# A change to a kernel

A Trainium2 kernel in raw Bass. Each change is traced through the code before it is run; then its result is given, and at the end why.

## The inputs

From the reference program:

~~~python
kernel_name = 'mk_gnn_resnorm_d1_gnn_r8_36cd62'
_drawn_inputs = setup_inputs
def setup_inputs(seed: int=0):
    np.random.seed(seed)
    _w = jnp.asarray
    def _rec_inputs():
        import jax
        import jax.numpy as jnp
        _gk = jax.random.key(seed)
        x = -0.000202 + 1 * jax.random.normal(jax.random.fold_in(_gk, 1), (12500, 128), jnp.float32)
        _s = jax.random.randint(jax.random.fold_in(_gk, 2), (100000,), 0, 12500, jnp.int32)
        _d = jax.random.randint(jax.random.fold_in(_gk, 3), (100000,), 0, 12500, jnp.int32)
        _loop = jnp.arange(12500, dtype=jnp.int32)
        src = jnp.concatenate([_s, _d, _loop])
        dst = jnp.concatenate([_d, _s, _loop])
        _o = jnp.argsort(dst, stable=True)
        src = src[_o]
        dst = dst[_o]
        edge_attr_128 = -4.21973e-05 + 0.999841 * jax.random.normal(jax.random.fold_in(_gk, 11), (212500, 128), jnp.float32)
        return (x, src, dst, edge_attr_128)
    x, src, dst, edge_attr_128 = _rec_inputs()
    def _L0_gnn_setup():
        import jax, jax.numpy as jnp
        import numpy as np
        NUM_HEADS = 8
        BN_EPS = 1e-05
        ATTN_EPS = 1e-06
        key = jax.random.key(seed)
        N, E, D = (6250, 75000, 128)
        ks = jax.random.split(key, 7)
        s = 1.0 / np.sqrt(D).astype(np.float32)
        return {'x': jax.random.normal(ks[0], (N, D), jnp.float32), 'edge_attr': jax.random.normal(ks[1], (E, D), jnp.float32), 'WQ': jax.random.normal(ks[2], (D, D), jnp.float32) * s, 'WK': jax.random.normal(ks[3], (D, D), jnp.float32) * s, 'WV': jax.random.normal(ks[4], (D, D), jnp.float32) * s, 'WE': jax.random.normal(ks[5], (D, D), jnp.float32) * s, 'bn_gamma': jnp.ones((D,), jnp.float32), 'bn_beta': jnp.zeros((D,), jnp.float32), 'edge_index': jax.random.randint(ks[6], (2, E), 0, N, dtype=jnp.int32)}
    _L0_gnn_all = _L0_gnn_setup()
    _L0_gnn_in = {k: v for k, v in _L0_gnn_all.items() if k in ('WQ', 'WK', 'WV', 'WE', 'bn_gamma', 'bn_beta')}
    del _L0_gnn_all
    return {'x': x, 'src': src, 'dst': dst, 'edge_attr_128': edge_attr_128, 'L0_gnn_WQ': _L0_gnn_in['WQ'], 'L0_gnn_WK': _L0_gnn_in['WK'], 'L0_gnn_WV': _L0_gnn_in['WV'], 'L0_gnn_WE': _L0_gnn_in['WE'], 'L0_gnn_bn_gamma': _L0_gnn_in['bn_gamma'], 'L0_gnn_bn_beta': _L0_gnn_in['bn_beta']}
def setup_inputs(seed=0):
    import zlib
    import numpy as np
    out = dict(_drawn_inputs(seed))
    spreads = {'L0_gnn_bn_gamma': (1.0, 0.2), 'L0_gnn_bn_beta': (0.0, 0.1)}
    factors = {}
    for name, (base, spread) in spreads.items():
        noise = np.random.default_rng([zlib.crc32(name.encode()), seed]).standard_normal(out[name].shape)
        drawn = base * np.exp(spread * noise) if base else spread * noise
        out[name] = jnp.asarray(drawn.astype(out[name].dtype))
    for name, factor in factors.items():
        out[name] = (out[name] * factor).astype(out[name].dtype)
    return out
~~~

## The kernel

This version passes the check below. Parts that the changes do not touch are left out, as marked.

~~~python
P = 128
HEADS = 8
TILES = 4
EG = P * TILES
WIN = 42
PARTS = 3
ROWS = WIN * PARTS
SLOTS = 16
EARS = 8
# ... lines 10 to 19 stand in the diff
LAG = 5
SHIFT = 8
REACH = 640
HALF = 128
FAR = -(1 << 20)
E_REAL = 212500
BN_EPS = 1e-5
ATTN_EPS = 1e-6
LN_EPS = 1e-5
def build(nc, x, xT, src, dst, dst_rows, first, first_tiles, edgeT, wq, wk, wv, we, gamma, beta, out):
# ... lines 30 to 37 left out
    N, D = out.shape
# ... lines 39 to 42 left out
    DH = D // HEADS
    KV = 2 * D
    TURNS = NG // SLOTS
    LAST_TILES = -(-(E - (NG - 1) * EG) // P)
    CHUNKS = -(-N // NB)
# ... lines 48 to 52 left out
    PIECE = TILES * KV
    ROOM0 = SLOTS - LIFT
    PIECES = -(-N // PIECE)
    LOADS = [(0, 512), (512, 1024), (1024, 2048), (2048, 4096), (4096, 6144), (6144, 8192), (8192, 10240), (10240, N)]
    assert D == P and SLOTS % EARS == 0 and EARS % QUAD == 0 and NG % SLOTS == 0 and ROWS <= P and NT == src.shape[1] and LASTB <= NB and (N - (CHUNKS - 1) * NB) % TILES == 0
    assert REACH + WIN <= 2 * BLK and NX == (TURNS + 1) * BLK and 0 < PIECES - LIFT < ROOM0 - 1 and LASTB % TILES == 0
    with ExitStack() as ctx:
# ... lines 60 to 65 left out
        kv_rows = nc.dram_tensor("kv_rows", (N, KV), F32).ap()
        q_rows = nc.dram_tensor("q_rows", (NX, PARTS * D), BF16).ap()
        q_parts = q_rows.rearrange("n (k d) -> (n k) d", k=PARTS)
        rel_rows = nc.dram_tensor("rel_rows", (NG, EG), BF16).ap()
        z_far = nc.dram_tensor("z_far", (HEADS, N), F32).ap()
        spare_ps = bank("spare_ps")
        qe_ps = [bank(f"qe_ps{b}") for b in range(2)]
        eh_ps = [bank(f"eh_ps{b}") for b in range(2)]
        agg_ps = [bank(f"agg_ps{b}") for b in range(2)]
        aux_ps = bank("aux_ps")
        msg_ps = [agg_ps[b][:, 0:WIN] for b in range(2)]
# ... lines 77 to 83 stand in the diff
        q_ps = [aux_ps, spare_ps]
        yT_ps = [spare_ps] + qe_ps + eh_ps + agg_ps + [aux_ps]
        acc = sb("acc", [P, NPAD])
        ring = sb("ring", [P, SLOTS * PIECE])
        kv = ring[:, :].rearrange("p (s j d) -> p s j d", s=SLOTS, j=TILES)
        ea = sb("ea", [P, EARS, EG])
        src_t = sb("src_t", [P, NT], I32)
        rel_t = sb("rel_t", [P, NT])
        dst_t = rel_t[:, :].bitcast(I32)
        first_t = sb("first_t", [P, NG], I32)
        ident = sb("ident", [P, P])
# ... lines 95 to 99 left out
        sel0 = sb("sel0", [2 * HEADS, HEADS])
        w_kv = sb("w_kv", [P, KV])
# ... lines 102 to 115 left out
        ssum = sb("ssum", [P, TILES * HEADS])
        sclip = sb("sclip", [P, 2, TILES * HEADS])
        score = sb("score", [P, 4, TILES * HEADS])
        xq = sb("xq", [P, BLK])
        q_st = sb("q_st", [P, 2, TILES, PARTS, D], BF16)
        q_rest = sb("q_rest", [P, TILES, D])
        z_live = sb("z_live", [P, ZW])
        xs = sb("xs", [P, NB])
        z_eps = sb("z_eps", [P, TILES * HEADS])
        z_rec = sb("z_rec", [P, TILES * HEADS])
        z_wide = sb("z_wide", [P, TILES * HEADS, DH])
# ... lines 127 to 131 left out
        xT_early = acc
        low, both = (ea[:, k:k + 4, :].rearrange("p s e -> p (s e)")[:, 0:NT] for k in (0, 4))
        ZP = 80
        zeros = ea[0:ZP, 0:3, :].rearrange("p s e -> p (s e)")[:, 0:HEADS * N // ZP]
# ... lines 136 to 138 left out
        KVB = 8
        TP = NT // P
        dst_r = sb("dst_r", [P, NT], I32)[:, :]
        rel_r = rel_wide[:, :, :].rearrange("p s e -> p (s e)")[:, 0:NT]
        first_r, low_r, high_r, mid_r = (sb(f"{k}_r", [P, TP], I32) for k in ("first", "low", "high", "mid"))
        turn_r, lag_r, end_r = (sb(f"{k}_r", [P, TP]) for k in ("turn", "lag", "end"))
        steps_i = xq[:, BLK - WIN:BLK].bitcast(I32)
        steps = xq[:, BLK - 2 * WIN:BLK - WIN]
        tile_i = xq[:, 0:TP * TURNS].bitcast(I32)
        raw = sb("raw", [P, RAWS, EG])
        more_raw = onehot[:, :, :, :].rearrange("p s j w -> p (s j w)")[:, 0:(KVB - ROOM0 - RAWS) * EG].rearrange("p (s e) -> p s e", e=EG)
# ... lines 150 to 155 stand in the diff
        y_sum = ea[:, 4:8, :]
        y_sq = [z_wide[:, :, :].rearrange("p q d -> p (q d)"), kq[:, :, :].rearrange("p j d -> p (j d)")]
        BANKS = len(yT_ps)
        PAIRS = TURNS // 2
        o_rows = ring[:, (ROOM0 - 2) * PIECE:ROOM0 * PIECE].rearrange("p (s j d) -> p s j d", s=4, j=TILES)
        ident_zero = sem("ident_zero")
        consts_made = sem("consts_made")
        consts_cast = sem("consts_cast")
# ... lines 164 to 169 left out
        proj_ready = sem("proj_ready")
        proj_low = sem("proj_low")
        proj_high = sem("proj_high")
        kv_stored = [sem(f"kv_stored{s}") for s in range(KVB)]
# ... lines 174 to 182 left out
        xq_landed = sem("xq_landed")
        q_ready = sem("q_ready")
        q_hi = sem("q_hi")
        q_rem = sem("q_rem")
        q_mid = sem("q_mid")
        q_lo = sem("q_lo")
        q_stored = sem("q_stored")
        ea_landed = [sem(f"ea_landed{s}") for s in range(EARS // QUAD)]
        win_landed = [sem(f"win_landed{s}") for s in range(EARS)]
        kv_landed = [sem(f"kv_landed{s}") for s in range(SLOTS)]
        lift_turned = sem("lift_turned")
        lift_copied = sem("lift_copied")
# ... lines 195 to 217 left out
        z_moved = sem("z_moved")
# ... lines 219 to 248 left out
        st_z = ring[0:HEADS, HEAD * PIECE:HEAD * PIECE + NPAD]
# ... lines 250 to 262 left out
        def strays(eng, before, group_body, after, count_of=NG):
# ... lines 264 to 272 left out
        def room_of(s):
            return (s + ROOM0) % SLOTS
        def raw_of(g, j):
            room = room_of(g)
            if room >= KVB:
                return kv[:, room, j, 0:D]
            return raw[:, g, j * D:(j + 1) * D] if g < RAWS else more_raw[:, g - RAWS, j * D:(j + 1) * D]
        def late(lo, hi):
            cut = LIFT * PIECE
# ... lines 282 to 286 left out
        def twice(turn, s):
            return turn * (SLOTS // EARS) + s // EARS + 1
# ... lines 289 to 293 left out
        def stores_into(s):
            return 16 * sum(len(pieces_of(nodes_of(c))) for c in range(s, CHUNKS, KVB))
# ... lines 296 to 307 left out
        def _(sp):
            sp.dma_start(src_t[:, 0:LIFT * TILES], src[:, 0:LIFT * TILES]).then_inc(idx_landed[0], 16)
            for k, w in enumerate((wk, wv)):
                sp.dma_start(w_kv[:, k * D:(k + 1) * D], w).then_inc(w_landed, 16)
            for k, (lo, hi) in enumerate(LOADS):
                sp.dma_start(xT_early[:, lo:hi], xT[:, lo:hi]).then_inc(x_landed[k], 16)
# ... lines 314 to 326 left out
            soon = (LIFT + SOON) * TILES
            sp.dma_start(src_t[:, LIFT * TILES:soon], src[:, LIFT * TILES:soon]).then_inc(idx_landed[1], 16)
            sp.dma_start(gam[:, :], gamma.rearrange("(d a) -> d a", a=1)).then_inc(gb_landed, 16)
            sp.dma_start(bet[:, :], beta.rearrange("(d a) -> d a", a=1)).then_inc(gb_landed, 16)
            def q_block(n0):
                return q_rows[ds(n0, BLK), :].rearrange("(p j) d -> p j d", j=TILES)
            for c in range(CHUNKS):
                s, parts = c % KVB, nodes_of(c)
                sp.wait_ge(proj_low, c + 1)
# ... lines 336 to 344 stand in the diff
            sp.dma_start(src_t[:, soon:NT], src[:, soon:NT]).then_inc(idx_landed[2], 16)
            def stray_loads(quad):
                for k in range(QUAD):
                    g = quad * QUAD + k
                    sp.wait_ge(st_begun, g + 1)
                    sp.dma_start(st_ea, edgeT[ds(quad, 1), :, k * EG:(k + 1) * EG].rearrange("a d e -> (a d) e")).then_inc(st_loaded, 16)
                    for to, ends in ((st_src, src), (st_dst, dst)):
                        sp.dma_start(to[:, :], ends[:, ds(g * TILES, TILES)]).then_inc(st_loaded, 16)
# ... lines 353 to 359 left out
            def load_places(t, u):
                _, s, n = group(t, u)
                half = s // QUAD % (EARS // QUAD)
# ... lines 363 to 365 left out
                sp.dma_start(rel_wide[:, half, :], four).then_inc(rel_landed[half], 16)
            def load_edges(t, u, quad):
                _, s, n = group(t, u)
                half = s // QUAD % (EARS // QUAD)
                if not early(n, EARS):
                    sp.wait_ge(eh_ready, n - EARS + QUAD)
                four = ea[:, half * QUAD:(half + 1) * QUAD, :].rearrange("p s e -> p (s e)")
                sp.dma_start(four, edgeT[ds(quad, 1), :, :].rearrange("a d e -> (a d) e")).then_inc(ea_landed[half], 16)
# ... lines 374 to 379 left out
            def load_finished_z(t, n0, size):
                sp.wait_ge(z_turned, t)
                sp.dma_start(z_live[HEADS:2 * HEADS, 0:size], z_far[:, ds(n0, size)]).then_inc(fin_z, 16)
            def load_finished_x(t, n0, size):
                sp.wait_ge(h_done, t)
                sp.dma_start(xs[:, 0:size], xT[:, ds(n0, size)]).then_inc(fin_x, 16)
            def edge_turn(t):
                turn = t if isinstance(t, int) else None
# ... lines 388 to 396 stand in the diff
                        load_finished_z(t, t * BLK - BLK, BLK)
                    if u % QUAD == 0:
# ... lines 399 to 405 stand in the diff
            edge_turn(0)
            sp.wait_ge(z_zeroed, 16)
            with sp.Fori(1, TURNS - 1) as t:
                edge_turn(t)
            edge_turn(TURNS - 1)
            for u in range(PIECES):
                if u == 0:
                    load_finished_z(TURNS, (TURNS - 1) * BLK, LASTB)
# ... lines 414 to 418 left out
            for k in range(TURNS):
                s, size = k % 4, size_of(k)
                sp.wait_ge(o_done, k + 1)
                rows = out[k * BLK:k * BLK + size, :].rearrange("(p j) d -> p j d", j=TILES)
                for lo, hi in out_pieces(k):
                    sp.dma_start(rows[lo:hi], o_rows[lo:hi, s]).then_inc(out_stored[s], 16)
# ... lines 425 to 427 left out
        def _(pool):
            nc.gpsimd.memset(ident[:, :], 0.0).then_inc(ident_zero, 1)
            nc.gpsimd.memset(zeros, 0.0).then_inc(zeros_made, 1)
            pool.wait_ge(ident_zero, 1)
            nc.gpsimd.affine_select(out=ident[:, :], in_=ident[:, :], compare_op=ALU.not_equal, fill=1.0, base=0,
# ... lines 433 to 437 left out
            def stray_gathers(g):
# ... lines 439 to 441 left out
                for j in range(TILES):
                    for rows, ends, to in ((kv_rows, st_src, st_kv), (x, st_safe, st_x)):
                        pool.indirect_dma_start(
                            out=to[:, j, :], out_offset=None, in_=rows,
                            in_offset=bass.IndirectOffsetOnAxis(ap=ends[:, j:j + 1], axis=0),
                        ).then_inc(st_gathered, 16)
            def lift(g, landed):
                for j in range(TILES):
                    pool.indirect_dma_start(
                        out=raw_of(g, j), out_offset=None, in_=x,
                        in_offset=bass.IndirectOffsetOnAxis(ap=src_t[:, g * TILES + j:g * TILES + j + 1], axis=0),
                    ).then_inc(landed, 16)
            def strays_over():
                pool.wait_ge(st_begun, NG + 1)
                pool.wait_ge(st_stored, 16)
                for g in range(LIFT):
                    lift(g, st_gathered)
            pool.wait_ge(idx_landed[0], 16)
            for g in range(LIFT):
                if g >= 2:
                    pool.wait_ge(proj_high, PACE[g - 2])
                if room_of(g) == SLOTS - 2:
                    pool.wait_ge(setup_step, 5)
                lift(g, kv_landed[room_of(g)])
            pool.wait_ge(rel_made, 1)
            nc.gpsimd.memset(z_live[0:HEADS, :], 0.0).then_inc(z_moved, 1)
            for s in range(KVB):
                pool.wait_ge(kv_stored[s], stores_into(s))
            def gather(n):
# ... lines 471 to 478 stand in the diff
                    pool.wait_ge(agg_ready, n - SLOTS + 1)
                for j in range(tiles_of(n)):
                    pool.indirect_dma_start(
                        out=kv[:, s, j, :], out_offset=None, in_=kv_rows,
                        in_offset=bass.IndirectOffsetOnAxis(ap=src_t[:, n * TILES + j:n * TILES + j + 1], axis=0),
                    ).then_inc(kv_landed[s], 16)
            for n in range(LIFT, LIFT + HEAD):
                gather(n)
            strays(pool, lambda: None, stray_gathers, strays_over)
            for n in range(LIFT + HEAD, NG):
                gather(n)
            for k in range(TURNS):
# ... lines 491 to 497 left out
                cut = min(max(LIFT * PIECE - k * BLK, 0), size)
# ... lines 499 to 504 left out
        def _(act):
            def highest(k, b, q, parts):
                act.wait_ge(q_ready, k + 1)
                whole = q[0:parts, :].rearrange("p (j d) -> p j d", j=TILES)
                nc.scalar.copy(q_st[0:parts, b, :, 0, :], whole).then_inc(q_hi, 1)
            def middle(k, b, rest, parts):
                act.wait_ge(q_rem, k + 1)
                nc.scalar.copy(q_st[0:parts, b, :, 1, :], rest[0:parts]).then_inc(q_mid, 1)
            QP = BLK // TILES
            for c in range(CHUNKS):
                parts = nodes_of(c)
                act.wait_ge(proj_ready, 2 * c + 1)
                if c >= KVB:
                    act.wait_ge(kv_stored[c % KVB], 16 * (c // KVB))
                rows = kv[0:parts, c % KVB, 0:2, :].rearrange("p j d -> p (j d)")
                nc.scalar.copy(rows, proj_ps[c % 3][0][0:parts, :]).then_inc(proj_low, 1)
                if c == 1:
                    for k in range(2):
                        highest(k, k, q_ps[k], QP)
# ... lines 524 to 529 stand in the diff
                act.wait_ge(st_clip, g + 1)
                nc.scalar.activation(score[:, 0, :], sclip[:, 1, :], ACT.Exp).then_inc(st_exp, 1)
                act.wait_ge(st_added, (g + 1) * SWEEP)
            strays(act, lambda: None, stray_activations, lambda: act.wait_ge(st_stored, 16))
            act.wait_ge(st_begun, 1)
            def place(t, u, k):
                turn, s, n = group(t, u, k)
                half = s // QUAD % (EARS // QUAD)
                if s % QUAD == 0:
                    act.wait_ge(rel_landed[half], 16 * twice(turn, s))
                if not early(n, 4):
                    act.wait_ge(qe_ready, n - 3)
                nc.scalar.activation(ohT[:, s % 4, :], rel_wide[0:ROWS, half, s % QUAD * EG:(s % QUAD + 1) * EG], ACT.Square, bias=minus_w[0:ROWS, :]).then_inc(ohT_squared, 1)
                act.wait_ge(ohT_squared, n + 1)
                nc.scalar.activation(ohT[:, s % 4, :], ohT[:, s % 4, :], ACT.Relu, scale=-1.0, bias=ones[0:ROWS, :]).then_inc(ohT_made, 1)
            def exponent(t, u):
                _, s, n = group(t, u)
                act.wait_ge(clip_done, n + 1)
                sums = tiles_of(n) * HEADS
                nc.scalar.activation(score_ps[s % 2][:, 0:sums], sclip[:, s % 2, 0:sums], ACT.Exp).then_inc(exp_done, 1)
                if not early(n, 4):
                    act.wait_ge(agg_ready, n - 3)
                nc.scalar.activation(score[:, s % 4, 0:sums], sclip[:, s % 2, 0:sums], ACT.Exp).then_inc(score_kept, 1)
            def z_shift(t, parts):
                act.wait_ge(z_turned, t + 1)
                nc.scalar.activation(z_eps[0:parts, :], zT_ps[0:parts, :], ACT.Identity, bias=eps_attn[0:parts, :]).then_inc(z_shifted, 1)
            def z_spread(t, parts):
# ... lines 557 to 568 stand in the diff
                            middle(t + 2, 0, q_rest, QP)
                    if turn != 0:
                        if u == 9:
                            z_shift(t, QP)
                        if u == 11:
# ... lines 574 to 593 stand in the diff
                place(0, u, 0)
            edge_turn(0)
            with act.Fori(1, TURNS - 1) as t:
                edge_turn(t)
            edge_turn(TURNS - 1)
            z_shift(TURNS, LASTB // TILES)
            z_spread(TURNS, LASTB // TILES)
            act.wait_ge(bn_step, 1)
            nc.scalar.activation(bn[:, 2:3], bn[:, 1:2], ACT.Sqrt, bias=eps_bn[:, :]).then_inc(bn_std, 1)
            def norm_nodes(k, blocks):
# ... lines 604 to 631 left out
        def _(pe):
            QP = BLK // TILES
            def project_q(q, rows, size):
                for j in range(TILES):
                    last = pe.matmul(q[0:size // TILES, j * D:(j + 1) * D], rows[:, j:size:TILES], w_q[:, :], start=True, stop=True)
                last.then_inc(q_ready, 1)
            pe.wait_ge(w_landed, 32)
            for c in range(CHUNKS):
                parts = nodes_of(c)
                pe.wait_ge(x_landed[load_of(c)], 16)
                for half in range(2):
                    if c >= 3:
                        pe.wait_ge((proj_low, proj_high)[half], c - 2)
                    for j in (2 * half, 2 * half + 1):
                        rows = xT_early[:, c * NB + j:c * NB + parts * TILES:TILES]
                        last = pe.matmul(proj_ps[c % 3][half][0:parts, (j % 2) * KV:(j % 2 + 1) * KV], rows, w_kv[:, :], start=True, stop=True)
                    last.then_inc(proj_ready, 1)
                if c == 1:
# ... lines 650 to 659 stand in the diff
                pe.wait_ge(st_gathered, 16 * 2 * TILES * (g + 1))
                for j in range(TILES):
                    op = pe.transpose(aux_ps[:, j * P:(j + 1) * P], st_x[:, j, :], ident[:, :])
                op.then_inc(st_turned, 1)
                for j in range(TILES):
                    pe.matmul(eh_ps[0][:, j * P:(j + 1) * P], st_ea[:, j * P:(j + 1) * P], we_sb[:, :], start=True, stop=True)
                pe.wait_ge(st_copied, g + 1)
                for j in range(TILES):
                    op = pe.matmul(eh_ps[1][:, j * P:(j + 1) * P], st_xT[:, j * P:(j + 1) * P], w_q[:, :], start=True, stop=True)
                op.then_inc(st_products, 1)
                def sweep(v):
                    pe.wait_ge(st_onehots, g * SWEEP + v + 1)
                    for j in range(TILES):
                        pe.matmul(qe_ps[0][:, 0:2 * HALF], st_kv[:, j, D:KV], st_onehot[:, j, :], start=(j == 0), stop=(j == TILES - 1))
                    for j in range(TILES):
                        op = pe.matmul(qe_ps[1][0:HEADS, 0:2 * HALF], score[:, 0, j * HEADS:(j + 1) * HEADS], st_onehot[:, j, :], start=(j == 0), stop=(j == TILES - 1))
# ... lines 676 to 678 left out
            strays(pe, lambda: None, stray_products, lambda: pe.wait_ge(st_gathered, 16 * TILES * (2 * NG + LIFT)))
# ... lines 680 to 684 left out
            def lift_turn(g):
                pe.wait_ge(kv_landed[room_of(g)], 16 * TILES)
                if g >= 2:
                    pe.wait_ge(lift_copied, g - 1)
                for j in range(TILES):
                    last = pe.transpose(lift_t[g % 2][:, j * P:(j + 1) * P], raw_of(g, j), ident[:, :])
                last.then_inc(lift_turned, 1)
            def lift_project(g):
                pe.wait_ge(lift_copied, g + 1)
                for half in range(2):
                    if g >= 2:
                        pe.wait_ge((proj_low, proj_high)[half], CHUNKS + g - 1)
                    for j in (2 * half, 2 * half + 1):
# ... lines 698 to 709 stand in the diff
                pe.wait_ge(ohT_made, n + 1)
                for j in range(tiles_of(n)):
                    last = pe.matmul(qe_ps[s % 2][:, j * P:(j + 1) * P], ohT[:, s % 4, j * P:(j + 1) * P], q_win[:, s % EARS, :], start=True, stop=True)
                last.then_inc(qe_ready, 1)
            def edge_product(t, u, k):
                turn, s, n = group(t, u, k)
                if s % QUAD == 0:
                    pe.wait_ge(ea_landed[s // QUAD % (EARS // QUAD)], 16 * twice(turn, s))
                if not early(n, 2):
                    pe.wait_ge(prod_done, n - 1)
                for j in range(tiles_of(n)):
                    last = pe.matmul(eh_ps[s % 2][:, j * P:(j + 1) * P], ea[:, s % EARS, j * P:(j + 1) * P], we_sb[:, :], start=True, stop=True)
                last.then_inc(eh_ready, 1)
            def sum_range(t, u):
# ... lines 724 to 726 left out
                for j in range(tiles_of(n)):
                    pe.matmul(msg_ps[s % 2], kv[:, room_of(s), j, D:KV], onehot[:, s % 8, j, :], start=(j == 0), stop=(j == tiles_of(n) - 1))
                for j in range(tiles_of(n)):
                    last = pe.matmul(z_ps[s % 2], score[:, s % 4, j * HEADS:(j + 1) * HEADS], onehot[:, s % 8, j, :], start=(j == 0), stop=(j == tiles_of(n) - 1))
                last.then_inc(agg_ready, 1)
            def turn_z(t, added, parts):
                pe.wait_ge(fin_z, 16 * t)
                pe.wait_ge(agg_added, added)
                for j in range(TILES):
                    to = zT_ps[0:parts, j * HEADS:(j + 1) * HEADS]
                    last = pe.matmul(to, z_live[0:2 * HEADS, j * parts:(j + 1) * parts], sel0[:, :], start=True, stop=True)
                last.then_inc(z_turned, 1)
            def turn_back(t, parts):
                pe.wait_ge(zw_done, t)
                for j in range(TILES):
                    quarter = z_wide[0:parts, j * HEADS:(j + 1) * HEADS, :].rearrange("p h d -> p (h d)")
                    last = pe.transpose(aux_ps[:, j * parts:(j + 1) * parts], quarter, ident[0:parts, 0:parts])
                last.then_inc(rT_turned, 1)
            def edge_turn(t):
# ... lines 746 to 753 stand in the diff
                            turn_z(t, t * SLOTS + LAG, QP)
                        if u == 12:
# ... lines 756 to 764 stand in the diff
                for _ in range(count):
                    pe.matmul(spare_ps[:, 0:D], ohT[:, 0, 0:P], q_win[:, 0, :], start=True, stop=True)
            for u in range(2):
                edge_product(0, u, 0)
                spread_q(0, u, 0)
            edge_turn(0)
            with pe.Fori(1, TURNS - 1) as t:
                edge_turn(t)
# ... lines 773 to 775 left out
            for k in range(TURNS):
# ... lines 777 to 780 left out
                for j in range(TILES):
                    last = pe.matmul(yT_ps[k % BANKS][0:size // TILES, j * P:(j + 1) * P], y_sum[:, s, j * (size // TILES):(j + 1) * (size // TILES)], centre[:, :], start=True, stop=True)
                last.then_inc(yT_ready, 1)
        @block.vector
        def _(dve):
            QP = BLK // TILES
# ... lines 787 to 791 left out
            nc.vector.tensor_scalar(centre[:, :], ident[:, :], -1.0 / D, None, ALU.add)
            nc.vector.tensor_tensor(sel0[:, :], ident[0:2 * HEADS, 0:HEADS], ident[0:2 * HEADS, HEADS:2 * HEADS], ALU.add)
# ... lines 794 to 800 left out
            for k, (reached, count, lag) in enumerate(((kq, turn_r, 0), (q_rest, lag_r, (SLOTS - LAG) * TILES))):
# ... lines 802 to 812 left out
            def remainder(k, b, q, rest, parts):
                dve.wait_ge(q_hi, k + 1)
                whole = q[0:parts, :].rearrange("p (j d) -> p j d", j=TILES)
                nc.vector.tensor_tensor(rest[0:parts], whole, q_st[0:parts, b, :, 0, :], ALU.subtract).then_inc(q_rem, 1)
            def lowest(k, b, rest, parts):
                dve.wait_ge(q_mid, k + 1)
                nc.vector.tensor_tensor(q_st[0:parts, b, :, 2, :], rest[0:parts], q_st[0:parts, b, :, 1, :], ALU.subtract).then_inc(q_lo, 1)
            def clear(c):
                hi = c * NB + nodes_of(c) * TILES if c < CHUNKS - 1 else NPAD
                nc.vector.memset(acc[:, c * NB:hi], 0.0).then_inc(acc_clear, 1)
            for c in range(CHUNKS):
                parts = nodes_of(c)
                dve.wait_ge(proj_ready, 2 * c + 2)
                if c >= KVB:
                    dve.wait_ge(kv_stored[c % KVB], 16 * (c // KVB))
                rows = kv[0:parts, c % KVB, 2:4, :].rearrange("p j d -> p (j d)")
                nc.vector.tensor_copy(rows, proj_ps[c % 3][1][0:parts, :]).then_inc(proj_high, 1)
                if c == 2:
                    remainder(0, 0, q_ps[0], q_rest, QP)
                    remainder(1, 1, q_ps[1], kq, QP)
# ... lines 833 to 841 stand in the diff
                    nc.vector.tensor_scalar(hi_i, base_i[:, SLOTS:SLOTS + NG], float(REACH), float(N - WIN), ALU.add, ALU.min).then_inc(setup_step, 1)
                    nc.vector.tensor_tensor(mid_i, first_t[:, :], base_i[:, SLOTS - LAG:SLOTS - LAG + NG], ALU.max).then_inc(setup_step, 1)
                if c == 8:
                    dve.wait_ge(setup_step, 4)
                    nc.vector.tensor_tensor(first_t[:, :], mid_i, hi_i, ALU.min).then_inc(setup_step, 1)
                if c == 10:
                    dve.wait_ge(setup_step, 5)
                    wide = first_t[:, :].unsqueeze(2).to_broadcast([P, NG, TILES])
# ... lines 850 to 868 left out
            clear(CHUNKS - 2)
            clear(CHUNKS - 1)
# ... lines 871 to 876 left out
            dve.wait_ge(acc_clear, CHUNKS)
            def weigh(v_room, room, done):
                v = v_room.rearrange("p j (h d) -> p j h d", d=DH)
                tiles = v_room.shape[1]
                wide = room.rearrange("p (j h) -> p j h", j=tiles).unsqueeze(3).to_broadcast([P, tiles, HEADS, DH])
                nc.vector.tensor_tensor(v, v, wide, ALU.mult).then_inc(done, 1)
            def stray_clear():
                for s in range(KVB):
                    dve.wait_ge(kv_stored[s], stores_into(s))
                for g in range(LIFT):
                    dve.wait_ge(kv_landed[room_of(g)], 16 * TILES)
                nc.vector.memset(st_z, 0.0).then_inc(st_cleared, 1)
                dve.wait_ge(st_cleared, 1)
            def stray_sums(g):
# ... lines 891 to 917 left out
                weigh(st_kv[:, :, D:KV], score[:, 0, :], st_keyed)
                def sweep(v):
# ... lines 920 to 922 left out
                    for half, key in enumerate((st_key, st_key_hi)):
                        op = nc.vector.tensor_tensor(st_onehot[:, :, half * HALF:(half + 1) * HALF], places,
# ... lines 925 to 927 left out
                    for sums, part in ((acc, qe_ps[0]), (st_z, qe_ps[1][0:HEADS])):
# ... lines 929 to 951 left out
            def add_range(t, u, k, node):
                turn, s, n = group(t, u, k)
# ... lines 954 to 956 left out
                place = nc.s_assert_within(node - turn * BLK + (BLK if s < SHIFT else 0), 0, ZW - WIN,
                                           skip_runtime_bounds_check_because="first was bounded on the chip to the blocks of its turn")
                nodes, heads = acc[:, ds(node, WIN)], z_live[0:HEADS, ds(place, WIN)]
                nc.vector.tensor_tensor(nodes, nodes, msg_ps[s % 2], ALU.add)
                nc.vector.tensor_tensor(heads, heads, z_ps[s % 2], ALU.add).then_inc(agg_added, 1)
            def none(width):
                return zero_ps.to_broadcast([HEADS, width])
            def move_z(t):
                dve.wait_ge(agg_added, t * SLOTS + SHIFT)
                dve.wait_ge(z_turned, t + 1)
                nc.vector.tensor_tensor(z_live[0:HEADS, 0:BLK], z_live[0:HEADS, BLK:2 * BLK], none(BLK), ALU.add).then_inc(z_moved, 1)
                dve.wait_ge(z_moved, 3 * t + 3)
                nc.vector.tensor_tensor(z_live[0:HEADS, BLK:ZW - BLK], z_live[0:HEADS, 2 * BLK:ZW], none(ZW - 2 * BLK), ALU.add).then_inc(z_moved, 1)
                dve.wait_ge(z_moved, 3 * t + 4)
                nc.vector.memset(z_live[0:HEADS, ZW - BLK:ZW], 0.0).then_inc(z_moved, 1)
                dve.wait_ge(z_moved, 3 * t + 5)
            def z_reciprocal(t, parts):
                dve.wait_ge(z_shifted, t)
                nc.vector.reciprocal(z_rec[0:parts, :], z_eps[0:parts, :]).then_inc(zr_done, 1)
            def attend(t, n0, size):
                dve.wait_ge(rT_turned, t)
                m = acc[:, ds(n0, size)]
                nc.vector.tensor_tensor(m, m, aux_ps[:, 0:size], ALU.mult).then_inc(att_done, 1)
            def add_x(t, n0, size):
                dve.wait_ge(fin_x, 16 * t)
                dve.wait_ge(att_done, t)
                h = acc[:, ds(n0, size)]
                nc.vector.tensor_tensor(h, h, xs[:, 0:size], ALU.add).then_inc(h_done, 1)
# ... lines 985 to 990 stand in the diff
                for u in range(SLOTS):
                    go, s, n = group(t, u)
                    b = s % 2
                    room = room_of(s)
                    if early(n, LIFT):
                        dve.wait_ge(proj_low, CHUNKS + n + 1)
                        dve.wait_ge(proj_high, CHUNKS + n + 1)
                    else:
                        dve.wait_ge(kv_landed[room], 16 * (TILES * go + tiles_of(n)))
                    dve.wait_ge(qe_ready, n + 1)
                    tiles = tiles_of(n)
                    rows = kq[:, 0:tiles, :]
                    qe = qe_ps[b][:, 0:tiles * D].rearrange("p (j d) -> p j d", j=tiles)
                    nc.vector.tensor_tensor(rows, kv[:, room, 0:tiles, 0:D], qe, ALU.mult).then_inc(kq_done, 1)
# ... lines 1005 to 1009 left out
                    nc.vector.tensor_tensor(rows, rows, eh, ALU.mult).then_inc(prod_done, 1)
                    dve.wait_ge(prod_done, n + 1)
                    sums = tiles * HEADS
                    nc.vector.tensor_reduce(ssum[:, 0:sums], rows.rearrange("p j (h d) -> p (j h) d", d=DH), AX.X, ALU.add).then_inc(ssum_done, 1)
                    dve.wait_ge(ssum_done, n + 1)
                    nc.vector.tensor_scalar(sclip[:, b, 0:sums], ssum[:, 0:sums], -5.0, 5.0, ALU.max, ALU.min).then_inc(clip_done, 1)
                    if not early(n, 2):
                        add_range(t, u, -2, node)
                    if u + 3 < left:
# ... lines 1019 to 1025 stand in the diff
                            lowest(t + 2, 0, q_rest, QP)
                    if u == SHIFT + 1:
                        move_z(t)
                    if turn != 0:
                        if u == 10:
                            z_reciprocal(t, QP)
                        if u == 14:
                            attend(t, t * BLK - BLK, BLK)
                        if u == 15:
# ... lines 1035 to 1047 stand in the diff
                one_hot(0, u, 0, 0)
            edge_turn(0)
            with dve.Fori(1, TURNS - 1) as t:
                edge_turn(t)
            edge_turn(TURNS - 1)
            for u in (SLOTS - 2, SLOTS - 1):
                add_range(TURNS - 1, u, 0, range_of(TURNS - 1, u, 0))
            dve.wait_ge(agg_added, NG)
            z_reciprocal(TURNS, LASTB // TILES)
            attend(TURNS, (TURNS - 1) * BLK, LASTB)
# ... lines 1058 to 1070 left out
            def y_variance(k):
                i, half, parts = k // 2, k % 2 * TILES, size_of(k) // TILES
                dve.wait_ge(ysq_done, k + 1)
                nc.vector.tensor_reduce(ysq[0:parts, i % 2, half:half + TILES], y_sq[k % 2][0:parts, :].rearrange("p (j d) -> p j d", j=TILES), AX.X, ALU.add).then_inc(yvar_done, 1)
# ... lines 1075 to 1077 left out
            def normalise(k):
                i, half, s, parts = k // 2, k % 2 * TILES, k % 4, size_of(k) // TILES
# ... lines 1080 to 1082 left out
                wide = yrec[0:parts, i % 2, half:half + TILES].unsqueeze(2).to_broadcast([parts, TILES, D])
# ... lines 1084 to 1132 left out
~~~

## The check

Each version is built for the chip and then run in the instruction-level simulator with its race detector on. The run must end, and the outputs must be finite and agree with the reference within bounds. A version can fail by a data race, a semaphore race, a deadlock, NaN or inf, wrong values, a read of memory that it has not written, or a refusal by the build. The simulator fills memory that was never written with NaN and refuses most reads of bytes that still belong to an earlier tile.

## Change 1, to the kernel above

~~~diff
--- before.py
+++ after.py
@@ -10,10 +10,11 @@
 QUAD = 4
 HEAD = 1
 LIFT = 12
+AHEAD = 4
 SOON = 32
 RAWS = 2
+Q_STORES = {4: 0, 5: 1, 14: 2}
 IDLE = {13: 18, 14: 6, 15: 16}
-TURNED = {13: 3, 14: 5, 15: 8}
 PACE = (2, 3, 5, 7, 8, 10, 12, 15, 17, 19)
 NB = 512
 BLK = 480
@@ -77,7 +78,7 @@
         z_ps = [agg_ps[b][0:HEADS, 64:64 + WIN] for b in range(2)]
         zT_ps = aux_ps[:, BLK:BLK + TILES * HEADS]
         places_ps = [agg_ps[b][:, 256:256 + WIN] for b in range(2)]
-        zero_ps = spare_ps[0:HEADS, 0:1]
+        zero_ps = agg_ps[1][0:HEADS, 500:501]
         in_ps = agg_ps[0][0:1, 320:321]
         score_ps = [qe_ps[b][:, 0:TILES * HEADS] for b in range(2)]
         proj_ps = [agg_ps, qe_ps, eh_ps]
@@ -150,6 +151,8 @@
         lift_x = [xs[:, :], z_wide[:, :, :].rearrange("p q d -> p (q d)")]
         lift_t = [spare_ps, aux_ps]
         lift_ps = [qe_ps, eh_ps]
+        late_t = [agg_ps[b][:, P:P + 384].rearrange("p (a c) -> p a c", c=192)[:, :, 0:P] for b in range(2)]
+        late_ps = [spare_ps, aux_ps]
         x_low = ring[:, ROOM0 * PIECE:SLOTS * PIECE]
         x_high = ring[:, 0:(PIECES - LIFT) * PIECE]
         y_one = ea[:, 0:4, :]
@@ -336,9 +339,10 @@
                 sp.wait_ge(proj_high, c + 1)
                 for lo, hi in pieces_of(parts):
                     sp.dma_start(rows_of(kv_rows, c)[lo:hi], kv[lo:hi, s, :, :]).then_inc(kv_stored[s], 16)
-                if c in (4, 5):
-                    sp.wait_ge(q_lo, c - 3)
-                    sp.dma_start(q_block((c - 4) * BLK), q_st[0:BLK // TILES, c - 4].rearrange("p j k d -> p j (k d)")).then_inc(q_stored, 16)
+                if c in Q_STORES:
+                    k = Q_STORES[c]
+                    sp.wait_ge(q_lo, k + 1)
+                    sp.dma_start(q_block(k * BLK), q_st[0:BLK // TILES, k % 2].rearrange("p j k d -> p j (k d)")).then_inc(q_stored, 16)
                 if c == 16:
                     sp.wait_ge(rel_made, 1)
                     sp.dma_start(rel_rows.rearrange("g e -> (g e)").rearrange("(p c) -> p c", p=P), rel_r).then_inc(rel_stored, 16)
@@ -388,9 +392,8 @@
                 for u in range(SLOTS):
                     if u == 0:
                         sp.wait_ge(q_stored, 16 * (t + 2) if turn != TURNS - 1 else 16 * (TURNS + 1))
-                        if turn != TURNS - 1:
-                            if turn != 0:
-                                sp.wait_ge(q_ready, t + 2)
+                        if turn not in (0, TURNS - 1):
+                            sp.wait_ge(q_ready, t + 2)
                             sp.dma_start(xq[:, :], xT[:, ds(t * BLK + 2 * BLK, BLK)]).then_inc(xq_landed, 16)
                     if u == 8 and turn != 0:
                         load_finished_x(t, t * BLK - BLK, BLK)
@@ -399,7 +402,7 @@
                         load_places(t, u)
                         load_edges(t, u, t * (SLOTS // QUAD) + u // QUAD)
                     load_range(t, u)
-                    if u == 15 and turn != TURNS - 1:
+                    if u == 15 and turn not in (0, TURNS - 1):
                         sp.wait_ge(q_lo, t + 3)
                         sp.dma_start(q_block(t * BLK + 2 * BLK), q_st[0:BLK // TILES, 0].rearrange("p j k d -> p j (k d)")).then_inc(q_stored, 16)
             sp.wait_ge(rel_stored, 16)
@@ -471,8 +474,6 @@
                 s = room_of(n % SLOTS)
                 if n == LIFT:
                     pool.wait_ge(idx_landed[1], 16)
-                if n in TURNED:
-                    pool.wait_ge(proj_high, CHUNKS + TURNED[n])
                 if n == LIFT + SOON:
                     pool.wait_ge(idx_landed[2], 16)
                 if n >= SLOTS:
@@ -524,6 +525,11 @@
                 if c == 2:
                     middle(0, 0, q_rest, QP)
                     middle(1, 1, kq, QP)
+                if c == 9:
+                    act.wait_ge(q_stored, 16)
+                    highest(2, 0, aux_ps, QP)
+                if c == 11:
+                    middle(2, 0, q_rest, QP)
             def stray_activations(g):
                 act.wait_ge(st_turned, g + 1)
                 nc.scalar.copy(st_xT, aux_ps[:, :]).then_inc(st_copied, 1)
@@ -557,12 +563,39 @@
                 act.wait_ge(zr_done, t)
                 wide = z_rec[0:parts, :].unsqueeze(2).to_broadcast([parts, TILES * HEADS, DH])
                 nc.scalar.copy(z_wide[0:parts], wide).then_inc(zw_done, 1)
+            def lift_copy(g):
+                act.wait_ge(lift_turned, g + 1)
+                if g >= 2:
+                    act.wait_ge(proj_ready, 2 * (CHUNKS + g - 1))
+                nc.scalar.copy(lift_x[g % 2], lift_t[g % 2][:, :]).then_inc(lift_copied, 1)
+            def lift_keep(g):
+                act.wait_ge(proj_ready, 2 * (CHUNKS + g) + 1)
+                if room_of(g) < KVB:
+                    act.wait_ge(kv_stored[room_of(g)], stores_into(room_of(g)))
+                rows = kv[:, room_of(g), 0:2, :].rearrange("p j d -> p (j d)")
+                nc.scalar.copy(rows, lift_ps[g % 2][0][:, :]).then_inc(proj_low, 1)
+            def late_copy(g):
+                act.wait_ge(lift_turned, g + 1)
+                act.wait_ge(proj_ready, 2 * (CHUNKS + g - 1))
+                for b in range(2):
+                    half = lift_x[g % 2][:, b * 2 * P:(b + 1) * 2 * P].rearrange("p (a c) -> p a c", c=P)
+                    last = nc.scalar.copy(half, late_t[b])
+                last.then_inc(lift_copied, 1)
+            def late_keep(g):
+                act.wait_ge(proj_ready, 2 * (CHUNKS + g) + 1)
+                rows = kv[:, room_of(g), 0:2, :].rearrange("p j d -> p (j d)")
+                nc.scalar.copy(rows, late_ps[0][:, :]).then_inc(proj_low, 1)
             def edge_turn(t):
                 turn = t if isinstance(t, int) else None
                 left = SLOTS if turn == TURNS - 1 else 2 * SLOTS
                 for u in range(SLOTS):
                     exponent(t, u)
-                    if turn != TURNS - 1:
+                    if turn == 0:
+                        if u + AHEAD < LIFT:
+                            late_copy(u + AHEAD)
+                        if AHEAD <= u + AHEAD - 1 < LIFT:
+                            late_keep(u + AHEAD - 1)
+                    if turn not in (0, TURNS - 1):
                         if u == 3:
                             highest(t + 2, 0, aux_ps, QP)
                         if u == 5:
@@ -574,20 +607,9 @@
                             z_spread(t, QP)
                     if u + 4 < left:
                         place(t, u, 4)
-            def lift_copy(g):
-                act.wait_ge(lift_turned, g + 1)
-                if g >= 2:
-                    act.wait_ge(proj_ready, 2 * (CHUNKS + g - 1))
-                nc.scalar.copy(lift_x[g % 2], lift_t[g % 2][:, :]).then_inc(lift_copied, 1)
-            def lift_keep(g):
-                act.wait_ge(proj_ready, 2 * (CHUNKS + g) + 1)
-                if room_of(g) < KVB:
-                    act.wait_ge(kv_stored[room_of(g)], stores_into(room_of(g)))
-                rows = kv[:, room_of(g), 0:2, :].rearrange("p j d -> p (j d)")
-                nc.scalar.copy(rows, lift_ps[g % 2][0][:, :]).then_inc(proj_low, 1)
             lift_copy(0)
-            for g in range(LIFT):
-                if g + 1 < LIFT:
+            for g in range(AHEAD):
+                if g + 1 < AHEAD:
                     lift_copy(g + 1)
                 lift_keep(g)
             for u in range(4):
@@ -650,10 +672,13 @@
                     pe.wait_ge(wq_scaled, 1)
                     for k in range(2):
                         project_q(q_ps[k], xT_early[:, k * BLK:(k + 1) * BLK], BLK)
+                if c == 4:
+                    pe.wait_ge(q_rem, 1)
+                    project_q(aux_ps, xT_early[:, 2 * BLK:3 * BLK], BLK)
             pe.wait_ge(proj_low, CHUNKS)
             pe.wait_ge(proj_high, CHUNKS)
             pe.wait_ge(inside_done, 1)
-            pe.wait_ge(q_rem, 2)
+            pe.wait_ge(q_rem, 3)
             pe.matmul(in_ps, ones[:, :], inside[:, :], start=True, stop=True).then_inc(inside_sum, 1)
             def stray_products(g):
                 pe.wait_ge(st_loaded, 48 * (g + 1))
@@ -698,12 +723,26 @@
                         last = pe.matmul(lift_ps[g % 2][half][:, (j % 2) * KV:(j % 2 + 1) * KV], lift_x[g % 2][:, j * P:(j + 1) * P], w_kv[:, :], start=True, stop=True)
                     last.then_inc(proj_ready, 1)
             lift_turn(0)
-            for g in range(LIFT):
-                if g + 1 < LIFT:
+            for g in range(AHEAD):
+                if g + 1 < AHEAD:
                     lift_turn(g + 1)
                 lift_project(g)
-            pe.wait_ge(proj_low, CHUNKS + LIFT)
-            pe.wait_ge(proj_high, CHUNKS + LIFT)
+            pe.wait_ge(proj_low, CHUNKS + AHEAD)
+            pe.wait_ge(proj_high, CHUNKS + AHEAD)
+            def late_turn(g):
+                pe.wait_ge(kv_landed[room_of(g)], 16 * TILES)
+                if g > AHEAD:
+                    pe.wait_ge(lift_copied, g)
+                for j in range(TILES):
+                    last = pe.transpose(late_t[j // 2][:, j % 2, :], raw_of(g, j), ident[:, :])
+                last.then_inc(lift_turned, 1)
+            def late_project(g):
+                pe.wait_ge(lift_copied, g + 1)
+                for half in range(2):
+                    pe.wait_ge((proj_low, proj_high)[half], CHUNKS + g)
+                    for j in (2 * half, 2 * half + 1):
+                        last = pe.matmul(late_ps[half][:, (j % 2) * KV:(j % 2 + 1) * KV], lift_x[g % 2][:, j * P:(j + 1) * P], w_kv[:, :], start=True, stop=True)
+                    last.then_inc(proj_ready, 1)
             def spread_q(t, u, k):
                 turn, s, n = group(t, u, k)
                 pe.wait_ge(win_landed[s % EARS], 16 * twice(turn, s))
@@ -746,8 +785,8 @@
                 turn = t if isinstance(t, int) else None
                 left = SLOTS if turn == TURNS - 1 else 2 * SLOTS
                 for u in range(SLOTS):
-                    if u == 1 and turn != TURNS - 1:
-                        pe.wait_ge(xq_landed, 16 * (t + 1))
+                    if u == 1 and turn not in (0, TURNS - 1):
+                        pe.wait_ge(xq_landed, 16 * t)
                         project_q(aux_ps, xq, BLK)
                     if turn != 0:
                         if u == 7:
@@ -756,9 +795,13 @@
                             turn_back(t, QP)
                     if u + 2 < left:
                         edge_product(t, u, 2)
+                    if turn == 0 and u + AHEAD < LIFT:
+                        late_turn(u + AHEAD)
                     sum_range(t, u)
                     if u + 2 < left:
                         spread_q(t, u, 2)
+                    if turn == 0 and u + AHEAD < LIFT:
+                        late_project(u + AHEAD)
                     if turn == TURNS - 1 and u in IDLE:
                         keep_on(IDLE[u])
             def keep_on(count):
@@ -833,9 +876,17 @@
                 if c == 3:
                     lowest(0, 0, q_rest, QP)
                     lowest(1, 1, kq, QP)
-                if c >= 2:
-                    if c == 2:
-                        dve.wait_ge(q_ready, 2)
+                if c == 10:
+                    remainder(2, 0, aux_ps, q_rest, QP)
+                if c == 12:
+                    lowest(2, 0, q_rest, QP)
+                if c == 2:
+                    dve.wait_ge(q_ready, 2)
+                if c == 6:
+                    dve.wait_ge(q_ready, 3)
+                    clear(1)
+                    clear(2)
+                if c == 2 or c >= 5:
                     clear(c - 2)
                 if c == 7:
                     dve.wait_ge(ends_landed, 32)
@@ -985,6 +1036,10 @@
             def measure(t, n0, size):
                 dve.wait_ge(h_done, t + 1)
                 nc.vector.bn_stats(hstat[:, ds(t - 1, 1), :].rearrange("p a s -> p (a s)"), acc[:, ds(n0, size)]).then_inc(hstat_done, 1)
+            def late_keep(g):
+                dve.wait_ge(proj_ready, 2 * (CHUNKS + g) + 2)
+                rows = kv[:, room_of(g), 2:4, :].rearrange("p j d -> p (j d)")
+                nc.vector.tensor_copy(rows, late_ps[1][:, :]).then_inc(proj_high, 1)
             def edge_turn(t):
                 turn = t if isinstance(t, int) else None
                 left = SLOTS if turn == TURNS - 1 else 2 * SLOTS
@@ -1019,7 +1074,9 @@
                         one_hot(t, u, 3, b)
                     dve.wait_ge(exp_done, n + 1)
                     weigh(kv[:, room, 0:tiles, D:KV], score_ps[b][:, 0:sums], msg_done)
-                    if turn != TURNS - 1:
+                    if turn == 0 and AHEAD <= u + AHEAD - 1 < LIFT:
+                        late_keep(u + AHEAD - 1)
+                    if turn not in (0, TURNS - 1):
                         if u == 4:
                             remainder(t + 2, 0, aux_ps, q_rest, QP)
                         if u == 6:
@@ -1035,13 +1092,13 @@
                             add_x(t, t * BLK - BLK, BLK)
                         if u == 15:
                             measure(t, t * BLK - BLK, BLK)
-            for g in range(LIFT):
+            for g in range(AHEAD):
                 dve.wait_ge(proj_ready, 2 * (CHUNKS + g) + 2)
                 if room_of(g) < KVB:
                     dve.wait_ge(kv_stored[room_of(g)], stores_into(room_of(g)))
                 rows = kv[:, room_of(g), 2:4, :].rearrange("p j d -> p (j d)")
                 nc.vector.tensor_copy(rows, lift_ps[g % 2][1][:, :]).then_inc(proj_high, 1)
-            dve.wait_ge(lift_copied, LIFT)
+            dve.wait_ge(lift_copied, AHEAD)
             nc.vector.memset(zero_ps, 0.0).then_inc(z_moved, 1)
             dve.wait_ge(z_moved, 2)
             for u in range(3):
~~~

### Trace

1. Hunks in order.
   - Constants: `AHEAD = 4` and `Q_STORES` added, `TURNED` removed.
   - `zero_ps` moves from `spare_ps` to `agg_ps[1]` column 500.
   - `late_t` is added in both `agg_ps` banks, and `late_ps = [spare_ps, aux_ps]`.
   - SP stores q blocks 0, 1, 2 at c = 4, 5, 14; turn 0 neither loads xq nor stores q.
   - Pool loses its `proj_high` pacing waits.
   - ACT does `highest(2)` at c = 9 and `middle(2)` at c = 11. `late_copy` and `late_keep` run in turn 0, and the prologue lift stops at 4.
   - PE projects q block 2 into `aux_ps` at c = 4, waits `q_rem` 3, and adds `late_turn` and `late_project`.
   - DVE does `remainder(2)` at c = 10 and `lowest(2)` at c = 12, reorders the clears, and adds `late_keep`.

2. Columns. `agg_ps[b][:, 128:512]` split by 192 and cut to 128 gives columns 128-255 and 320-447. `msg_ps` uses 0-41, `z_ps` 64-105, `places_ps` 256-297, `zero_ps` 500. No bytes overlap in turn 0. `in_ps` at 320 belongs to the prologue, before the strays.

3. Raw data. `ROOM0` = 4, so groups 0-3 take rooms 4-7 and their raw rows sit in `raw` and `more_raw`. Groups 4-11 take rooms 8-15 with raw rows inside `kv`. `more_raw` lies in `onehot`, and DVE waits `lift_copied, AHEAD` before the first `one_hot`, which covers groups 2 and 3. Rooms 8-15 are never chunk rooms, so `late_keep` needs no `kv_stored` wait.

4. Does the late pipeline deadlock?
   - PE step 0: `edge_product(2)` needs `prod_done` 1; `late_turn(4)`; `sum_range(0)`; `spread_q(2)` needs `ohT_made` 3 (ACT placed 0-3 already); `late_project(4)` needs `lift_copied` 5.
   - ACT step 0: `exponent(0)`, then `late_copy(4)` with `lift_turned` 5 and `proj_ready` 2(CHUNKS+3), both reached.
   - Step 1: ACT `late_copy(5)` waits on PE `late_turn(5)`, which needs `lift_copied` 5. `late_keep(4)` on ACT and DVE needs `proj_ready` from PE step 0.
   - Middle, DVE step 4: it needs `proj_low` CHUNKS+5, given at ACT step 1.
   - Last, g = 11: turned and projected at u = 7, kept at u = 8, used at u = 11. No cycle appears.

5. Reuse in the late pipeline.
   - `lift_x[g % 2]` is rewritten after `proj_ready` 2(CHUNKS+g-1), which covers the projection of g-2.
   - `late_ps` is rewritten after `proj_low` and `proj_high` reach CHUNKS+g, which covers g-1.
   - `xs` (also `lift_x[0]`) is reloaded in turn 1 at u = 8. SP has by then waited `eh_ready` 16 for group 20's edges. PE issues that product at u = 13, behind `late_project(11)`, and its matmuls complete in program order. Closed.

6. The `zero_ps` memset against `late_turn(4)` in `agg_ps[1]`: `edge_product(2)` waits `prod_done` 1, and DVE waits `z_moved, 2` before that multiply. Ordered.

7. q block 2 in `aux_ps`. PE waits `q_rem, 1`, so block 0 has been read by ACT and DVE. `pe.wait_ge(q_rem, 3)` comes before the strays reuse the bank. `q_rest` is rewritten at c = 10, after `lowest(0)` on DVE at c = 3. On `xT_early`, which is `acc`: `dve.wait_ge(q_ready, 3)` at c = 6 precedes `clear(1)` and `clear(2)`, and block 2 covers columns 960-1439. `clear(0)` at c = 2 touches only columns 0-511. Closed.

8. q staging. `highest(2, 0, ...)` overwrites `q_st[..., 0]`, the source of the DMA storing block 0. Which line says that DMA is finished? `act.wait_ge(q_stored, 16)` at c = 9. SP issues store 0 at c = 4 and store 1 at c = 5, both with `.then_inc(q_stored, 16)`. Between them SP waits `proj_low`, `proj_high` and `q_lo`, none of which depends on store 0's completion.
   Both stores can therefore be in flight, and the semaphore can reach 16 through store 1, or through a mixture. The Trainium skill's DMA page states that completion is not FIFO per issuing engine, and that two in-flight DMAs sharing a semaphore let a wait pass before the earlier one has landed. Could ACT's wait at c = 8, `kv_stored[0]` 16, stand in? It covers chunk 0's store only, a different DMA. So the wait can be met by different increments, and the overwrite of slot 0 rests on it.

9. The second wait on that semaphore is SP at t = 0, `q_stored` ≥ 16 * 2 = 32. Before the change two stores existed by then, so 32 was the full total. Now the third store is issued at c = 14, giving a total of 48. If store 2 is issued before both others finish, 32 can be met by store 2 together with one of blocks 0 and 1, while window loads need both. Turn 1 waits 48, again a full total.
   By contrast, the printed waits elsewhere take full sums (`w_landed` 32, `st_loaded` 48 per group, 16 * TILES per room) or use a semaphore per slot (`kv_stored[s]`, `x_landed[k]`).

10. Bank sharing. In turn 0, PE at step u passes `edge_product(u+2)` on `prod_done` u+1, then transposes into both `agg_ps` banks. DVE after that same product runs `add_range(u-2)`, reading `agg_ps[u % 2]`. For u ≥ 2 nothing printed orders the two. The bytes differ but the bank and quadrants are the same, and the Trainium skill's PSUM page calls that a collision whatever the columns.
    Likewise `move_z` at u = 9 reads `agg_ps[1]` column 500 after `weigh` has released `msg_done`, so the group 9 matmuls into that bank may run beside it. `sum_range`'s own waits are left out; the finding on `late_turn` does not need them.

11. Pool. Gathers 13-15 fill rooms 1-3, whose stores are covered by the `kv_stored` waits over all KVB slots. The removed `TURNED` waits guarded no printed reader of those rooms.

12. Ranking. The earliest fault is the partial wait `q_stored, 16` at c = 9 in the prologue, with two unordered DMAs able to meet it; the wait for 32 with three stores repeats it. The bank collisions come later, in turn 0. The forecast is a semaphore race on `q_stored`, with the PSUM bank conflict as the alternative.

Verdict before the run: it fails with a semaphore race (chance of passing: 17 in 100).

### Result

The version failed with a semaphore race.

~~~text
SemaphoreRace: Activation (I-7139) waits for semaphore $144 q_stored >= 16, which can be met by SP (I-90) (incremented it to 16) and also by SP (I-95) (incremented it to 32): on hardware the wait may pass after either.
~~~

## Trying a fix

Step 8 found it. I-7139 is ACT's `act.wait_ge(q_stored, 16)` at `c == 9`; I-90 and I-95 fit the stores issued at `c = 4` and `c = 5`. Either can supply 16. The wait must take both increments, 32, before `highest(2, 0, aux_ps, QP)` overwrites slot 0.

~~~diff
--- before.py
+++ after.py
@@ -527,5 +527,5 @@
                     middle(1, 1, kq, QP)
                 if c == 9:
-                    act.wait_ge(q_stored, 16)
+                    act.wait_ge(q_stored, 32)
                     highest(2, 0, aux_ps, QP)
                 if c == 11:
~~~

Only stores 0 and 1 can precede this wait. Store 2 needs `q_lo` 3, which follows `highest(2)`, so SP's later wait for 32 is also closed by that order. No cycle arises: store 1 needs `q_lo` 2, and ACT has passed chunk 5 by then. The remaining risks are the PSUM bank sharing of step 10 and left-out scratch uses of `q_rest` or `q_st`. Chance of passing: 74 in 100.

The patched version failed with a data race.

~~~text
PsumBankConflict: PSUM bank conflict (core 0): DVE READ(agg_ps0) and the earlier PE WRITE(agg_ps0) both use PSUM bank 5, partitions 0-31, and nothing orders them: the earlier instruction is PE instruction #167 and engine DVE is only synchronized with PE instructions through #153. Two engines may not access one 2048-byte PSUM bank within the same 32-partition quadrant at the same time, reads included and whether or not their bytes overlap (here partitions 0-127 on PE and 0-127 on DVE): the bank is one single-ported RAM per partition and the hardware does not arbitrate. On trn2 the NEFF runs to completion and NRT reports TRAINIUM_NC_ERROR_TYPE_PSUM_COLLISION (NRT_EXEC_COMPLETED_WITH_ERR, code 1004), a colliding read can return corrupted data and a colliding Activation or DVE write is mostly dropped; measured for every pairing of a PE write, an Activation read or write and a DVE read or write in one block, clean across quadrants and across banks. Order the two with a semaphore wait, or put them on different banks. (neuron-cc's scheduler fences such pairs, in a pass concourse does not ru
~~~

### A second try, on top of the first

The first fault is gone; one that it hid, forecast in step 10, now shows. PE #167 writes `agg_ps0`, bank 5, while DVE reads it, synchronised only through #153; the message's tail is cut. Likely `late_turn(6)` meets `add_range` of group 0: at u = 2, `prod_done` 3 releases PE before that DVE read. The change put `late_t` there. The transposes need a bank DVE never reads meanwhile. `spare_ps` serves if they follow `proj_low` CHUNKS + g, with ACT's keep of g - 1 before its copy of g. `move_z` has the same slip: it reads `agg_ps[1]` beside group 9's matmuls. In `agg_ps[0]`, group 8 can be awaited through `agg_ready`, and group 10 needs DVE's next `weigh`.

~~~diff
--- before.py
+++ after.py
@@ -79,5 +79,5 @@
         zT_ps = aux_ps[:, BLK:BLK + TILES * HEADS]
         places_ps = [agg_ps[b][:, 256:256 + WIN] for b in range(2)]
-        zero_ps = agg_ps[1][0:HEADS, 500:501]
+        zero_ps = agg_ps[0][0:HEADS, 500:501]
         in_ps = agg_ps[0][0:1, 320:321]
         score_ps = [qe_ps[b][:, 0:TILES * HEADS] for b in range(2)]
@@ -152,5 +152,5 @@
         lift_t = [spare_ps, aux_ps]
         lift_ps = [qe_ps, eh_ps]
-        late_t = [agg_ps[b][:, P:P + 384].rearrange("p (a c) -> p a c", c=192)[:, :, 0:P] for b in range(2)]
+        late_t = spare_ps
         late_ps = [spare_ps, aux_ps]
         x_low = ring[:, ROOM0 * PIECE:SLOTS * PIECE]
@@ -578,8 +578,5 @@
                 act.wait_ge(lift_turned, g + 1)
                 act.wait_ge(proj_ready, 2 * (CHUNKS + g - 1))
-                for b in range(2):
-                    half = lift_x[g % 2][:, b * 2 * P:(b + 1) * 2 * P].rearrange("p (a c) -> p a c", c=P)
-                    last = nc.scalar.copy(half, late_t[b])
-                last.then_inc(lift_copied, 1)
+                nc.scalar.copy(lift_x[g % 2], late_t[:, :]).then_inc(lift_copied, 1)
             def late_keep(g):
                 act.wait_ge(proj_ready, 2 * (CHUNKS + g) + 1)
@@ -592,8 +589,8 @@
                     exponent(t, u)
                     if turn == 0:
+                        if AHEAD <= u + AHEAD - 1 < LIFT:
+                            late_keep(u + AHEAD - 1)
                         if u + AHEAD < LIFT:
                             late_copy(u + AHEAD)
-                        if AHEAD <= u + AHEAD - 1 < LIFT:
-                            late_keep(u + AHEAD - 1)
                     if turn not in (0, TURNS - 1):
                         if u == 3:
@@ -732,8 +729,7 @@
             def late_turn(g):
                 pe.wait_ge(kv_landed[room_of(g)], 16 * TILES)
-                if g > AHEAD:
-                    pe.wait_ge(lift_copied, g)
+                pe.wait_ge(proj_low, CHUNKS + g)
                 for j in range(TILES):
-                    last = pe.transpose(late_t[j // 2][:, j % 2, :], raw_of(g, j), ident[:, :])
+                    last = pe.transpose(late_t[:, j * P:(j + 1) * P], raw_of(g, j), ident[:, :])
                 last.then_inc(lift_turned, 1)
             def late_project(g):
@@ -1015,4 +1011,5 @@
             def move_z(t):
                 dve.wait_ge(agg_added, t * SLOTS + SHIFT)
+                dve.wait_ge(agg_ready, t * SLOTS + SHIFT + 1)
                 dve.wait_ge(z_turned, t + 1)
                 nc.vector.tensor_tensor(z_live[0:HEADS, 0:BLK], z_live[0:HEADS, BLK:2 * BLK], none(BLK), ALU.add).then_inc(z_moved, 1)
~~~

In turn 0 PE and ACT alternate on `spare_ps`: turn, copy, project, keep. PE and DVE alternate on `aux_ps`. The new wait for ACT's keep closes no cycle, since `exponent(u)` needs only products issued at earlier PE steps. `move_z` waits for group 8, which needs nothing behind it on DVE. The risk lies in left-out users of `spare_ps` or `zero_ps` and in further bank conflicts that the first one hid. Chance of passing: 77 in 100.

The patched version passed the check.

The pass confirms the wait for 32 and the patched turn 0 under the simulator; it was not run on a chip. Both races are cured with `AHEAD` kept. Given up is an overlap: PE's transposes of group g now wait for ACT's keep of g - 1, since both use `spare_ps`. No run reported `move_z`, so its hunk is unproven alone. That group 10 waits for `weigh` is a guess at `sum_range`'s left-out waits.

The pair named as likely in the second try does not fit the message. Before `add_range` of group 0, DVE has waited in `late_keep(4)` for `late_project(4)`, and the transposes of `late_turn(6)` come more than 28 PE instructions after that, while #167 is 14 after #153. Counting matmuls and transposes, 14 is the distance from the end of `spread_q(0)` to the second transpose of `late_turn(4)`. That points to a DVE read of `agg_ps[0]` in step 0, probably `one_hot` reading `places_ps[0]`, but those lines are left out. The patch takes the late transposes out of `agg_ps`, so it removes this pair as well as the one named.

## Why change 1 failed

The deciding rule is on the Trainium skill's DMA page: completion is not FIFO per issuing engine, and with two DMAs in flight on one semaphore a partial wait can pass early. Before the change, slot 0 was first rewritten in turn 0, behind SP's wait for the full 32 and the `xq` load.

The second fault falls under the skill's PSUM page: two engines may not use one bank and quadrant at once, whatever the columns. Before the change, the transposes of groups 4-11 were over before turn 0, and `zero_ps` had `spare_ps`, which PE did not write at `move_z`.

On a chip, slot 0 could be overwritten while store 0 still reads it, leaving wrong q rows in `q_rows`; a bank collision ends the run with status 1004 and can corrupt the read. Neither was run there.

The trace in hindsight. The forecast was right, and step 8 decided it; the first message confirms both increments and the ACT wait. One line of step 1 is too wide: Pool loses only the `TURNED` waits on `proj_high` and keeps the `PACE` waits; nothing in the verdict rests on it. Step 9's doubt about SP's wait for 32 depends on the fault of step 8: once ACT waits 32, store 2 cannot be issued before stores 0 and 1 have finished. The first try's run then bore out step 10 in that late transposes share an `agg_ps` bank with an unordered DVE read, but the instruction numbers do not fit its pair with `add_range`. Step 10 looked only from u = 2 on and did not ask who reads `places_ps`, which lies in the same banks. Step 2's disjoint bytes and step 6's ordering of one memset did not settle that. Step 10's point on `move_z` was never reported by a run; the patched version orders it too. Step 10 left out `sum_range`'s waits, and step 11 spoke only for printed readers.

To carry over. When a change reuses a staging buffer behind a semaphore shared by several DMA stores, count every store whose increment is ordered neither after the wait nor after the increments that the wait counts; the wait must include them all, or each slot must have its own semaphore. When it moves work into a PSUM bank, check every other engine's use of that bank in the same quadrants, whatever the columns.
